# A change to a kernel

A Trainium2 kernel in raw Bass. Each change is traced through the code before it is run; then its result is given, and at the end why.

## The inputs

From the reference program:

~~~python
kernel_name = 'mk_recurrent_d1_jaxref_r8_1110f9'
~~~

The reference program's inputs, by name, type and shape:

~~~text
L0_attn_hidden_states: float32 [4, 512, 256]
L0_attn_qkv_w: float32 [3072, 256]
L0_attn_g_w: float32 [2048, 256]
L0_attn_b_w: float32 [16, 256]
L0_attn_gk_w: float32 [16, 256]
L0_attn_conv_w: float32 [3072, 4]
L0_attn_out_norm_w: float32 [128]
L0_attn_o_w: float32 [256, 2048]
L0_ffn_w1: float32 [704, 256]
L0_ffn_w2: float32 [704, 256]
L0_ffn_w3: float32 [256, 704]
~~~

## The kernel

This version passes the check below. Parts that the changes do not touch are left out, as marked.

~~~python
from contextlib import ExitStack
import concourse.bass as bass
from concourse import mybir
F32 = mybir.dt.float32
BF16 = mybir.dt.bfloat16
I32 = mybir.dt.int32
ALU = mybir.AluOpType
ACT = mybir.ActivationFunctionType
AX = mybir.AxisListType
P = 128
NB = 4
HG = 4
NC = 4
SEQ = NC * P
NG = 4
NI = NB * NG
D = 256
KD = D // P
F = 704
# ... lines 20 to 28 stand in the diff
C_END = C_TRI + P
C_EYE = C_END
C_DRAM = C_EYE + SEQ
AT = (0, 3, 1, 2)
STEPS = 31
class Count:
    def __init__(self, sem, per, step=1, start=0):
        self.sem, self.per, self.step, self.start = sem, per, step, start
    def after(self, n, k):
        return (n * self.per + k) * self.step + self.start
# ... lines 39 to 80 left out
def bodies(eng, name_, stages, before={}, after={}, last={}):
    def body(k, parity):
        for stage in ORDER[name_]:
# ... lines 84 to 90 left out
                stages[name](n, (parity + shift) % 2, j)
            elif n == NI and stage in after:
# ... lines 93 to 112 stand in the diff
        def sb(name, shape, dt=F32):
# ... lines 114 to 116 left out
        xnT = sb("xnT", [P, KD, NB * SEQ])
        acc = sb("acc", [P, NB * NC * D])
        cs = sb("cs", [P, C_ALL])
# ... lines 120 to 122 left out
        HX = sb("HX", [P, NC, P], BF16)
        GX = sb("GX", [P, NC, HG * P], BF16)
        eG, eGC, wK = sb("eG", [P, NI * 16]), sb("eGC", [P, NI * 16]), sb("wK", [P, NI * 16])
        wv = sb("wv", [P, 1])
        KT, Kn, Vn = two("KT", SEQ), two("Kn", SEQ), two("Vn", SEQ)
        QT, SG, BP, PT = two("QT", 4 * SEQ), two("SG", 4 * SEQ), two("BP", 4 * SEQ), two("PT", 4 * SEQ)
        rk, eq2, so = two("rk", NC), two("eq2", 16), two("so", 16)
        wk, sR, dec = two("wk", 16), two("sR", 16), two("dec", 16)
        T32, T64, U = sb("T32", [P, 2 * SEQ]), sb("T64", [P, 2 * SEQ]), two("U", 4 * SEQ)
        OB = sb("OB", [P, 4 * SEQ])
        wt = sb("wt", [P, 6, KD, P])
        wot = sb("wot", [P, HG, D])
        cwt = sb("cwt", [P, 6, 4])
        taps4 = sb("taps4", [P, 4 * SEQ])
        xr, cacc = ([taps4[:, (2 * a + j) * SEQ:(2 * a + j + 1) * SEQ] for j in range(2)] for a in range(2))
        th = two("th", SEQ)
        sqr = two("sqr", SEQ)
        VT = sb("VT", [P, SEQ])
        gr = sb("gr", [P, SEQ])
        gsb = VT
        X32, X64 = sb("X32", [P, SEQ]), sb("X64", [P, SEQ])
        RY = sb("RY", [P, SEQ])
# ... lines 145 to 151 stand in the diff
        bX, bZ, bO, bY, bS = banks[3:8]
        def sem(name):
            return ctx.enter_context(nc.semaphore(name))
        def heads(t, c=None):
            a = t[:, :] if c is None else t[:, c * SEQ:(c + 1) * SEQ]
            return a.rearrange("p (h t) -> p h t", h=HG)
        def halves(t, c, odd, w):
            a = t[:, c * SEQ:(c + 1) * SEQ] if not isinstance(t, bass.AP) else t
            return a.rearrange("p (g a u) -> p g a u", a=2, u=w)[:, :, odd, :]
# ... lines 161 to 203 stand in the diff
                pool.tensor_copy(cau[:, :], c0[:, C_CAU - C_ALL:C_CAU - C_ALL + P]).then_inc(s_init, 1)
                pool.tensor_copy(one3[:, :], c0[:, C_THREE - C_ALL:C_THREE - C_ALL + P]).then_inc(s_init, 1)
# ... lines 206 to 246 stand in the diff
        w12 = [SG[0][:, j * KD * FP // 2:(j + 1) * KD * FP // 2].bitcast(BF16).rearrange("p (k f) -> p k f", k=KD) for j in range(2)]
        parts = [t[:, :].bitcast(BF16).rearrange("p (k t) -> p k t", k=KD) for t in (QT[0], BP[0], PT[0])]
        sums, thr, nthr = sqr[0][:, 0:6], sqr[0][:, 16:19], sqr[0][:, 32:35]
        hid = [t[:, j * SEQ:(j + 1) * SEQ] for t in (QT[1], PT[1]) for j in range(3)]
# ... lines 251 to 263 left out
        def up_tanh(act, b, m):
            act.wait_ge(f_up, b * FM + m + 1)
            act.wait_ge(f_hid, b * FM + (m or 1))
            act.activation(th[m % 2][:, :], banks[3 + m % 2][:, :], ACT.Tanh, scale=0.5).then_inc(f_th, 1)
        def hidden(dve, b, m):
            dve.wait_ge(f_th, b * FM + m + 1)
# ... lines 270 to 284 stand in the diff
        def gate_weights(eng, n):
            wait(eng, C["proj"], n, 6)
            eng.dma_start(wt[:, 2:6], wa[n % NG, :, 6:NT]).then_inc(C["wg"].sem, 16)
        def taps(eng, n):
            wait(eng, C["conv"], n - 1, 18)
            eng.dma_start(cwt[:], cw[n % NG]).then_inc(C["cl"].sem, 16)
# ... lines 291 to 299 stand in the diff
        def wait_bank(pe, name, n):
# ... lines 301 to 330 left out
        with nc.Block() as block:
            @block.tensor
            def _(pe):
# ... lines 334 to 341 left out
                    mm.then_inc(C["proj"].sem, 1)
# ... lines 343 to 348 left out
                    mm.then_inc(C["grp"].sem, 1)
# ... lines 350 to 354 left out
                    mm.then_inc(C["gtp"].sem, 1)
# ... lines 356 to 370 left out
                    mm.then_inc(C["stat"].sem, 1)
# ... lines 372 to 378 left out
                    mm.then_inc(C["sqp"].sem, 1)
# ... lines 380 to 384 left out
                    pe.matmul(b[:, :], HX[:, c, :], GX[:, c, :], start=False, stop=True).then_inc(C["ep"].sem, 1)
                def row_g(n, p, c):
                    wait_bank(pe, f"QR{c}", n)
                    pe.matmul(bank(f"QR{c}")[:, :], one3[:, :], GX[:, c, :], start=True, stop=True).then_inc(C["qrp"].sem, 1)
# ... lines 389 to 392 left out
                              start=True, stop=True).then_inc(C["qkp"].sem, 1)
# ... lines 394 to 399 left out
                    mm.then_inc(C["otp"].sem, 1)
                def out_proj(n, p, c):
# ... lines 402 to 404 left out
                    for h in range(HG):
                        mm = pe.matmul(bank(f"OUT{c}")[:, 0:D], OT[c % 2][:, h * P:(h + 1) * P], wot[:, h, :],
                                       start=(h == 0), stop=(h == HG - 1))
                    mm.then_inc(C["outp"].sem, 1)
                def unit(t, u, w, lo, hi):
                    return t[:, u * w + lo:u * w + hi]
                def odd_blocks(t, u):
                    return t[:, u * P:u * P + P].rearrange("p (m a t) -> p m a t", m=2, a=2)[:, :, 1, :]
# ... lines 413 to 418 stand in the diff
                    mm.then_inc(C["x32"].sem, 1)
                def ld(n, p, c):
                    wait(pe, C["xe32"], n, c + 1)
                    wait(pe, C["uf"], n, c)
                    for j in range(8):
                        mm = pe.matmul(unit(bZ, j, 64, 0, 64)[0:64], unit(X32, j, 64, 0, 64), odd_blocks(U[p], 8 * c + j), start=True, stop=True)
                    mm.then_inc(C["z32"].sem, 1)
# ... lines 426 to 431 left out
                    mm.then_inc(C["x64"].sem, 1)
# ... lines 433 to 437 left out
                    mm.then_inc(C["z64"].sem, 1)
                def ra(n, p, c):
                    wait(pe, C["s"], n, c)
                    wait(pe, C["oe"], n, c)
                    if n == NI - 1 and c == 2:
# ... lines 443 to 446 left out
                        for j in range(2, 6):
                            pe.matmul(bZ[:, 2:3], ones, sums[:, j:j + 1], start=(j == 2), stop=(j == 5))
                    pe.matmul(bO[:, :], KT[p][:, c * P:(c + 1) * P], S[:, :], start=True, stop=True).then_inc(C["ks"].sem, 1)
                def rb(n, p, c):
                    if c:
# ... lines 452 to 457 stand in the diff
                        rhs = RY[:, h * P:(h + 1) * P] if c else Vn[p][:, 0:P]
                        mm = pe.matmul(bY[:, h * P:(h + 1) * P], heads(U[p], c)[:, h, :], rhs, start=True, stop=True)
                    mm.then_inc(C["y"].sem, 1)
# ... lines 461 to 466 stand in the diff
                        wait(pe, C["oe"], n, 0)
                    for h in range(HG):
                        if c:
                            pe.matmul(bO[:, h * P:(h + 1) * P], heads(QT[p], c)[:, h, :], S[:, h * P:(h + 1) * P],
                                      start=True, stop=False)
                        mm = pe.matmul(bO[:, h * P:(h + 1) * P], heads(PT[p], c)[:, h, :], RY[:, h * P:(h + 1) * P],
                                       start=(c == 0), stop=True)
                    mm.then_inc(C["o"].sem, 1)
                def rd(n, p, c):
                    wait(pe, C["kh"], n, c + 1)
# ... lines 477 to 501 stand in the diff
                    for m in ms:
                        up(pe, 0, m)
                pe.sem_inc(C["outp"].sem, 1)
                pe.sem_inc(f_dn, 1)
                bodies(pe, "pe", dict(
                    P=project, G=lambda n, p, t: project(n, p, t + 6), GR=gram, GT=gram_t,
# ... lines 508 to 514 stand in the diff
            def _(act):
# ... lines 516 to 522 left out
                                   scale=cwt[:, t, 3:4]).then_inc(C["raw"].sem, 1)
# ... lines 524 to 532 left out
                    act.activation(th[t % 2][:, :], cacc[t % 2][:, :], ACT.Tanh, scale=0.5).then_inc(C["th"].sem, 1)
# ... lines 534 to 541 left out
                    act.activation(th[h % 2][:, :], bank(f"G{h}")[:, :], ACT.Tanh, scale=0.5).then_inc(C["th"].sem, 1)
# ... lines 543 to 551 left out
                    last.then_inc(C["gh"].sem, 1)
# ... lines 553 to 568 left out
                    act.activation(gr[:, :], bank(f"QR{c}")[:, :], ACT.Exp).then_inc(C["eq"].sem, 1)
# ... lines 570 to 575 left out
                    act.mul(y[96:128, :, 1, :], x[0:32, :, 1, :], -1.0).then_inc(C["xe32"].sem, 1)
                def le(n, p, c):
                    wait(act, C["x64"], n, c + 1)
                    act.mul(X64[64:128, :], bX[64:128, :], -1.0).then_inc(C["xe64"].sem, 1)
# ... lines 580 to 582 left out
                    act.copy(u[0:64, :, 64:128], bZ[0:64, :].rearrange("p (j u) -> p j u", j=8)).then_inc(C["uf"].sem, 1)
# ... lines 584 to 586 left out
                    act.copy(RY[:, :], bY[:, :]).then_inc(C["ye"].sem, 1)
# ... lines 588 to 590 left out
                    act.copy(OB[:, c * SEQ:(c + 1) * SEQ], bO[:, :]).then_inc(C["oe"].sem, 1)
# ... lines 592 to 594 left out
                    act.activation(sqr[1][:, :], KT[p][:, :], ACT.Square).then_inc(C["sq"].sem, 1)
# ... lines 596 to 601 left out
                    act.activation(sqr[c % 2][:, :], QT[p][:, c * SEQ:(c + 1) * SEQ], ACT.Square).then_inc(C["sq"].sem, 1)
# ... lines 603 to 605 left out
                    act.activation(o2[:, :], OB[:, c * SEQ:(c + 1) * SEQ], ACT.Square).then_inc(C["o2"].sem, 1)
                def scale_out(n, p, c):
                    wait(act, C["nf"], n, 1)
                    for h in range(HG):
# ... lines 610 to 628 stand in the diff
                    for m in ms:
                        up_tanh(act, 0, m)
# ... lines 631 to 637 stand in the diff
            def _(dve):
                def tap(d):
                    def conv(n, p, t):
# ... lines 641 to 646 left out
                                                 ALU.mult, ALU.add).then_inc(C["conv"].sem, 1)
# ... lines 648 to 662 left out
                    dve.scalar_tensor_tensor(dst, a, 1.0, b, ALU.add, ALU.mult).then_inc(C["silu"].sem, 1)
# ... lines 664 to 667 left out
                                             ALU.add, ALU.mult).then_inc(C["gate"].sem, 1)
# ... lines 669 to 678 left out
                    last.then_inc(C["gr"].sem, 1)
                def stats_q(n, p, _):
                    wait(dve, C["sqp"], n, 4)
                    dve.tensor_scalar(eq2[p][:, :], bank("SQ0")[:, 0:16], OUT_EPS * P, OUT_EPS * P * 4e-6,
                                      ALU.mult, ALU.add).then_inc(C["nq"].sem, 1)
# ... lines 684 to 688 left out
                                             ALU.mult, ALU.mult).then_inc(C["pt"].sem, 1)
                def build_b(n, p, c):
# ... lines 691 to 695 left out
                    b, pt = blocks(heads(BP[p], c)), blocks(heads(PT[p], c))
                    g = blocks(gr[:, c * P:(c + 1) * P].unsqueeze(1).to_broadcast([P, HG, P]))
                    dve.tensor_tensor(b[:, :, 0:4:3, :], pt[:, :, 0:2, :], g[:, :, 0:2, :], ALU.mult)
# ... lines 699 to 704 stand in the diff
                    dve.transpose(t32[0:32, :, 0:32], u[0:32, :, 0:32]).then_inc(C["tt"].sem, 1)
                    dve.transpose(t32[64:96, :, 32:64], u[64:96, :, 64:96]).then_inc(C["tt"].sem, 1)
                    wait(dve, C["x64"], n - 1, 2)
                    dve.transpose(t64[0:32, :, 0:32], u[0:32, :, 0:32]).then_inc(C["tt"].sem, 1)
                    dve.transpose(t64[32:64, :, 32:64], u[32:64, :, 32:64]).then_inc(C["tt"].sem, 1)
# ... lines 710 to 716 left out
                    dve.tensor_copy(u[64:96, :, 96:128], z[32:64, :, 1, :]).then_inc(C["u64"].sem, 1)
# ... lines 718 to 729 left out
                    last.then_inc(C["rr"].sem, 1)
# ... lines 731 to 747 left out
                    dve.tensor_reduce(so[p][:, 4 * c:4 * c + 4], heads(o2), AX.X, ALU.add).then_inc(C["sr"].sem, 1)
# ... lines 749 to 752 left out
                    dve.scalar_tensor_tensor(fx[:, :], so[p][:, :], 1.0 / P, eq2[p][:, :], ALU.mult, ALU.add).then_inc(C["fx"].sem, 1)
                def gated(n, p, c):
# ... lines 755 to 757 left out
                    dve.scalar_tensor_tensor(heads(OT[c % 2]), bank(f"OT{c}")[:, :].rearrange("p (h t) -> p h t", h=HG),
                                             wv[:, 0:1], sg, ALU.mult, ALU.mult).then_inc(C["ot"].sem, 1)
                def add_out(n, p, c):
# ... lines 761 to 805 stand in the diff
                            dve.memset(sums, 0.0).then_inc(f_sum, 1)
                            dve.wait_ge(f_w, 16 * (2 + FM))
                            dve.wait_ge(f_sum, 1)
                        for j in js:
                            src = raw[j] if j < 2 else (KT[0], Kn[0])[j - 2][:, :] if j < 4 else w3[4]
# ... lines 811 to 814 left out
                def ternary(j):
                    def go():
# ... lines 817 to 824 left out
                        done = 2 + 2 * j + (j == 2)
                        dve.wait_ge(f_q, done)
                        for i, (dst, src, low, r) in enumerate(todo):
                            dve.tensor_scalar(low, src, nthr[0:r, j:j + 1], None, ALU.is_lt).then_inc(f_q, 1)
                            dve.wait_ge(f_q, done + 1 + 2 * i)
                            dve.scalar_tensor_tensor(dst, src, thr[0:r, j:j + 1], low, ALU.is_gt, ALU.subtract).then_inc(f_q, 1)
                    return go
                def pads():
# ... lines 833 to 838 stand in the diff
                    for m in ms:
                        hidden(dve, 0, m)
                dve.sem_inc(f_hid, 1)
# ... lines 842 to 848 stand in the diff
            def _(pool):
                def q_decay(n, p, c):
                    wait(pool, C["eq"], n, c)
# ... lines 852 to 854 left out
                    pool.tensor_tensor(q, q, gr[:, :], ALU.mult).then_inc(C["qt"].sem, 1)
                def invert_blocks(n, p, j):
# ... lines 857 to 860 left out
                    for s in range(*((0, 11), (11, 21), (21, STEPS))[j]):
# ... lines 862 to 866 left out
                        pool.tensor_tensor(t, col, row, ALU.mult).then_inc(sub.sem, 1)
                        wait(pool, sub, n, 2 * s + 1)
                        u = blkU[:, 0:r, s + 1:32]
# ... lines 870 to 875 stand in the diff
                    r, g = each(rk[p][:, :], HG), bass.ds(n * 16, 16)
                    def by(t):
                        return t.rearrange("p (c h) -> p c h", c=NC)
                    wait(pool, C["kn_"], n, 1)
                    pool.tensor_tensor(by(wk[p][:, :]), by(wK[:, g]), r, ALU.mult).then_inc(C["ks_"].sem, 1)
                    pool.tensor_tensor(by(sR[p][:, :]), by(eG[:, g]), r, ALU.mult).then_inc(C["ks_"].sem, 1)
                    pool.tensor_copy(dec[p][:, :], eGC[:, g]).then_inc(C["ks_"].sem, 1)
# ... lines 883 to 885 left out
                    pool.tensor_tensor(fo[:, :], fx[:, :], nhalf[:, :], ALU.pow).then_inc(C["nf"].sem, 1)
                def k_scaled(n, p, c):
                    wait(pool, C["ks_"], n, 3)
                    wait(pool, C["kn"], n, 1)
# ... lines 890 to 897 stand in the diff
                def out_weights(n):
                    wait(sp, C["outp"], n - 1, 4)
                    sp.dma_start(wot[:], wo[n % NG]).then_inc(C["wol"].sem, 16)
                def blocks_out(n, p):
                    wait(sp, C["bp"], n, 4)
                    for b in range(4):
                        src = BP[p][32 * b:32 * b + 32, :].rearrange("p (u t) -> p u t", t=P)[:, :, 32 * AT[b]:32 * AT[b] + 32]
                        dst = diag.rearrange("(b u) r t -> b r u t", b=4)[b]
                        sp.dma_start(dst, src).then_inc(C["dgw"].sem, 16)
                    wait(sp, C["sub"], n - 1, 2 * STEPS)
                    wait(sp, C["tuw"], n - 1, 1)
                    sp.dma_start(blkU[:], cst[:, C_EYE:C_EYE + SEQ].rearrange("p (r t) -> p r t", t=32)).then_inc(C["eye"].sem, 16)
                    wait(sp, C["dgw"], n, 4)
                    sp.dma_start(blkB[:], diag.rearrange("k r t -> k (r t)").unsqueeze(1).to_broadcast([64, 2, 1024])).then_inc(C["dgr"].sem, 16)
# ... lines 912 to 914 left out
                    sp.dma_start(tri_d, blkU[:]).then_inc(C["tuw"].sem, 16)
                    wait(sp, C["tuw"], n, 1)
                def place_inverses(n, p):
                    wait(sp, C["y"], n - 2, 4)
                    wait(sp, C["tt"], n - 2, 4)
                    for b in range(4):
                        for q in range(2):
# ... lines 922 to 938 stand in the diff
                    place_inverses(n, n % 2)
# ... lines 940 to 1035 left out
def kernel(**inputs):
# ... lines 1037 to 1048 left out
        "wa": tiles.reshape(NG, NT, P, KD, P).transpose(0, 4, 1, 3, 2),
# ... lines 1050 to 1058 left out
    args = {k[3:]: nc.dram_tensor(k, v.shape, mb.dt.from_np(v.dtype), kind="ExternalInput").ap() for k, v in arrays.items()}
    args["rows"] = nc.dram_tensor("rows", (4 * P, 3, P), BF16, kind="Internal").ap()
    args["diag"] = nc.dram_tensor("diag", (64, 32, 32), F32, kind="Internal").ap()
    args["tri_d"] = nc.dram_tensor("tri_d", (P, 16, 32), F32, kind="Internal").ap()
# ... lines 1063 to 1066 left out
~~~

## The check

Each version is built for the chip and then run in the instruction-level simulator with its race detector on. The run must end, and the outputs must be finite and agree with the reference within bounds. A version can fail by a data race, a semaphore race, a deadlock, NaN or inf, wrong values, a read of memory that it has not written, or a refusal by the build. The simulator fills memory that was never written with NaN and refuses most reads of bytes that still belong to an earlier tile.

## Change 1, to the kernel above

~~~diff
--- before.py
+++ after.py
@@ -20,9 +20,7 @@
 FM = 6
 FR = F - (FM - 1) * P
 NT = 2 * HG + 2
-RSQRT_SEED = float(0x5F3759DF)
 OUT_EPS = 1e-5
-NEWTON = 3
 C_ID, C_STR, C_ONES = 0, 128, 256
 C_ALL = 384
 C_CAU, C_IND, C_THREE, C_TRI = C_ALL, C_ALL + P, C_ALL + P + HG * P, C_ALL + (2 + HG) * P
@@ -93,20 +91,6 @@
                 after[stage]()
     for k in range(-1, NI + 1):
         body(k, k % 2)
-RSQRT_STEPS = 3 + 3 * NEWTON
-def rsqrt_steps(dve, sem, done, x, h, y, t):
-    dve.wait_ge(sem, done)
-    dve.tensor_scalar(h, x, -0.5, None, ALU.mult).then_inc(sem, 1)
-    dve.tensor_scalar(y.bitcast(I32), x.bitcast(I32), 1, None, ALU.arith_shift_right).then_inc(sem, 1)
-    dve.wait_ge(sem, done + 2)
-    dve.tensor_scalar(y.bitcast(I32), y.bitcast(I32), -1.0, RSQRT_SEED, ALU.mult, ALU.add).then_inc(sem, 1)
-    for i in range(NEWTON):
-        dve.wait_ge(sem, done + 3 + 3 * i)
-        dve.tensor_tensor(t, y, y, ALU.mult).then_inc(sem, 1)
-        dve.wait_ge(sem, done + 4 + 3 * i)
-        dve.tensor_tensor(t, t, h, ALU.mult).then_inc(sem, 1)
-        dve.wait_ge(sem, done + 5 + 3 * i)
-        dve.scalar_tensor_tensor(y, t, 1.5, y, ALU.add, ALU.mult).then_inc(sem, 1)
 def attention_kernel(nc, x, wa, cw, bgk, wo, onw, w1t, w2t, w3t, cst, rows, diag, tri_d, out):
     ctx = ExitStack()
     with ctx:
@@ -145,7 +129,6 @@
         S, o2 = sb("S", [P, SEQ]), sb("o2", [P, SEQ])
         Kh, OT = two("Kh", SEQ), two("OT", SEQ)
         blkB, blkU, blkt = sb("blkB", [P, 32, 32]), sb("blkU", [P, 16, 32]), sb("blkt", [P, 144])
-        newton = [sqr[0][:, 16 * j:16 * j + 16] for j in range(4)]
         kx, fx, fo = sb("kx", [P, NC]), sb("fx", [P, 16]), sb("fo", [P, 16])
         nhalf = sb("nhalf", [P, 16])
         banks = [ctx.enter_context(nc.psum_tensor(f"bank{j}", [P, 512], F32)) for j in range(8)]
@@ -161,43 +144,98 @@
         def each(v, n=P):
             return v.unsqueeze(2).to_broadcast([P, v.shape[1], n])
         ident = cs[:, C_ID:C_ID + P]
-        X = [QT[t // 8][:, (t % 8) * D:(t % 8 + 1) * D] for t in range(16)]
-        bst, mv = SG[0][:, 0:96], SG[0][:, 128:160]
-        zs, na, ez, spl = SG[0][:, 256:768], SG[0][:, 768:1280], SG[0][:, 1280:1792], SG[1][:, 0:512]
-        gl, lb, Gs, Hs, Ws = (SG[1][:, 512 + 256 * j:768 + 256 * j] for j in range(5))
-        rowf = BP[0][:, 0:512]
-        rest = BP[0][:, 512:1024]
-        rowp = BP[1][:, 0:768].bitcast(BF16).rearrange("p (q a t) -> p q a t", q=4, a=3)
-        c0 = PT[0][:, 0:C_END - C_ALL]
-        bgs = BP[1][:, 1024:1088].rearrange("p (k o) -> p k o", k=KD)
+        X = [(OB, PT[1])[t // 8][:, (t % 8) * D:(t % 8 + 1) * D] for t in range(16)]
+        SETS = ((0, 1), (1, 3))
+        bst, mv, vx, ry = (KT[1][:, lo:hi] for lo, hi in ((0, 96), (96, 128), (128, 144), (144, 160)))
+        c0, bgs = SG[1][:, 0:C_END - C_ALL], SG[1][:, C_END - C_ALL:C_END - C_ALL + 64].rearrange("p (k o) -> p k o", k=KD)
+        def scratch(t, at, *widths):
+            views = []
+            for w in widths:
+                views.append(t[:, at:at + w])
+                at += w
+            return views
+        sig = [scratch(QT[1], 1536, *(4 * [128])), scratch(QT[1], 0, *(4 * [384]))]
+        gates = [scratch(BP[1], 1344, 64, 64, 128, 64), scratch(SG[1], 960, 192, 192, 384, 192)]
+        rowf = [scratch(BP[1], 1664, 128, 128), scratch(BP[1], 0, 384, 384)]
+        rowp = [t.bitcast(BF16).rearrange("p (b a t) -> p b a t", a=3, t=P) for t in (SG[0][:, 0:192], BP[1][:, 768:1344])]
+        s_x, s_c, s_c0, s_bg = [sem(f"x_loaded{j}") for j in range(4)], sem("constants_loaded"), sem("first_constants_loaded"), sem("bgk_loaded")
+        s_init, s_late, s_ln, s_pow = sem("constants_cast"), sem("cleared_late"), sem("layernorm_steps"), sem("deviations_ready")
+        s_xt, s_xte, s_rows = sem("x_transposed"), sem("xT_copied"), sem("rows_stored")
+        s_z, s_zc, s_abs, s_exp, s_log = ([sem(f"{x}{j}") for j in range(2)] for x in ("z_ready", "z_steps", "abs_ready", "exp_ready", "log_ready"))
+        s_cum, s_g, s_w, s_rt, s_split = ([sem(f"{x}{j}") for j in range(2)] for x in ("cumsum_ready", "G_steps", "weights_ready", "rows_transposed", "split_steps"))
+        s_eg = [sem(f"decays_ready{j}") for j in range(2)]
+        LN = (0, 13)
+        def center(dve, j):
+            b0, nb = SETS[j]
+            ts, done = range(4 * b0, 4 * (b0 + nb)), LN[j]
+            for t in ts:
+                if t % 4 == 0:
+                    dve.wait_ge(s_x[t // 4], 16)
+                dve.bn_stats(bst[:, 6 * t:6 * t + 6], X[t]).then_inc(s_ln, 1)
+            for i, t in enumerate(ts):
+                dve.wait_ge(s_ln, done + i + 1)
+                dve.bn_aggr(mv[:, 2 * t:2 * t + 2], bst[:, 6 * t:6 * t + 6]).then_inc(s_ln, 1)
+            dve.wait_ge(s_ln, done + 8 * nb)
+            var = mv.rearrange("p (t a) -> p t a", a=2)[:, ts[0]:ts[-1] + 1, 1]
+            dve.tensor_scalar(vx[:, ts[0]:ts[-1] + 1], var, 1e-5, None, ALU.add).then_inc(s_ln, 1)
+        def deviations(pool, j):
+            b0, nb = SETS[j]
+            pool.wait_ge(s_ln, LN[j] + 8 * nb + 1)
+            ts = slice(4 * b0, 4 * (b0 + nb))
+            pool.tensor_tensor(ry[:, ts], vx[:, ts], nhalf[:, 0:4 * nb], ALU.pow).then_inc(s_pow, 1)
+        def scale_rows(dve, b):
+            dve.wait_ge(s_pow, 1 + (b > 0))
+            for t in range(4 * b, 4 * b + 4):
+                dve.tensor_scalar(X[t], X[t], mv[:, 2 * t:2 * t + 1], ry[:, t:t + 1], ALU.subtract, ALU.mult).then_inc(s_ln, 1)
+        def rows_scaled(b):
+            return 13 if b == 0 else 13 + 25 + 4 * b
+        def x_transposes(pe, b, to):
+            pe.wait_ge(s_ln, rows_scaled(b))
+            if b > 1:
+                pe.wait_ge(s_xte, 2 * b)
+            for kk in range(KD):
+                for j in range(4):
+                    mm = pe.transpose(to[kk][:, j * P:(j + 1) * P], X[4 * b + j][:, kk * P:(kk + 1) * P], ident)
+                mm.then_inc(s_xt, 1)
+        def x_copies(act, b, to):
+            for kk in range(KD):
+                act.wait_ge(s_xt, 2 * b + kk + 1)
+                act.copy(xnT[:, kk, b * SEQ:(b + 1) * SEQ], to[kk][:, :]).then_inc(s_xte, 1)
+        C = {name: Count(sem(name), per) for name, per in dict(
+            proj=NT, raw=6, conv=18, th=6 + HG, silu=6, sq=5, stat=1, sqp=4, nk=1, kn_=1, ks_=3, nq=1,
+            tkp=1, kn=1, tvp=1, vn=1, grp=1, gh=1, gtp=1, gr=1, ep=4, e=4, bp=4, qkp=4, pt=4, qrp=3, eq=3, qt=3,
+            gate=4, sub=2 * STEPS, tt=4, x32=2, xe32=2, z32=2, u64=2, x64=2, xe64=2, z64=2, uf=2,
+            ks=3, rr=3, y=4, ye=4, o=4, oe=4, su=3, s=3, kh=3, o2=4, sr=4, fx=1, nf=1, fs=4, otp=4, ot=4,
+            outp=4, acc=4).items()}
+        C["outp"].start = 1
+        for name, per in dict(wkv=1, wq=1, wg=1, cl=1, wol=1, rowl=2, dgw=4, dgr=1, eye=1, tuw=1, ur=8).items():
+            C[name] = Count(sem(name + "_dma"), per, 16)
         with nc.Block() as block:
-            s_x, s_c, s_bg, s_rows = [sem(f"x_loaded{j}") for j in range(4)], sem("constants_loaded"), sem("bgk_loaded"), sem("rows_stored")
-            s_init, s_ln, s_xt, s_xte = sem("constants_cast"), sem("layernorm_steps"), sem("x_transposed"), sem("xT_copied")
-            s_z, s_zc, s_abs, s_exp, s_log = sem("z_ready"), sem("z_steps"), sem("abs_ready"), sem("exp_ready"), sem("log_ready")
-            s_cum, s_g, s_w, s_rt, s_split = sem("cumsum_ready"), sem("G_steps"), sem("weights_ready"), sem("rows_transposed"), sem("split_steps")
-            s_eg = sem("decays_ready")
             @block.sync
             def _(sp):
                 xv = x.rearrange("(n t p) d -> n p t d", p=P, n=4)
-                for j in range(4):
-                    half = QT[j // 2][:, (j % 2) * 4 * D:(j % 2 + 1) * 4 * D]
+                def load_x(j):
+                    half = (OB, PT[1])[j // 2][:, (j % 2) * 4 * D:(j % 2 + 1) * 4 * D]
                     sp.dma_start(half.rearrange("p (t d) -> p t d", d=D), xv[j]).then_inc(s_x[j], 16)
+                load_x(0)
                 sp.dma_start(cs[:, :], cst[:, 0:C_ALL]).then_inc(s_c, 16)
-                sp.dma_start(c0, cst[:, C_ALL:C_END]).then_inc(s_c, 16)
                 sp.dma_start(bgs, bgk).then_inc(s_bg, 16)
                 sp.dma_start(wv[:, :], onw).then_inc(s_bg, 16)
+                for j in range(1, 4):
+                    load_x(j)
+                sp.dma_start(wt[:, 2:6], wa[0, :, 2:6]).then_inc(C["wq"].sem, 16)
+                sp.dma_start(wot[:], wo[0]).then_inc(C["wol"].sem, 16)
                 sp.wait_ge(s_bg, 32)
             @block.gpsimd
             def _(pool):
-                for t in (T32, X32, X64, HX, GX):
+                pool.memset(nhalf[:, :], -0.5).then_inc(s_init, 1)
+                pool.wait_ge(s_init, 1)
+                for t in (HX, GX, X32, X64, T32):
                     pool.memset(t[:], 0.0).then_inc(s_init, 1)
-                pool.memset(acc[:, :], 0.0).then_inc(s_init, 1)
-                pool.memset(T64[:, :], 0.0).then_inc(s_init, 1)
-                for t in U:
-                    pool.memset(t[:, :], 0.0).then_inc(s_init, 1)
-                pool.memset(nhalf[:, :], -0.5).then_inc(s_init, 1)
-                pool.wait_ge(s_c, 32)
-                pool.wait_ge(s_init, 10)
+                deviations(pool, 0)
+                pool.wait_ge(s_c, 16)
+                pool.wait_ge(s_c0, 16)
+                pool.wait_ge(s_init, 6)
                 for c in range(NC):
                     pool.tensor_copy(GX[:, c, :], c0[:, C_IND - C_ALL:C_IND - C_ALL + 512]).then_inc(s_init, 1)
                     pool.tensor_copy(HX[:, c, :], c0[:, C_THREE - C_ALL:C_THREE - C_ALL + P]).then_inc(s_init, 1)
@@ -206,41 +244,19 @@
                 pool.tensor_copy(idb[:, :], ident).then_inc(s_init, 1)
             @block.vector
             def _(dve):
-                for t in range(16):
-                    if t % 4 == 0:
-                        dve.wait_ge(s_x[t // 4], 16)
-                    dve.bn_stats(bst[:, 6 * t:6 * t + 6], X[t]).then_inc(s_ln, 1)
-                for t in range(16):
-                    dve.wait_ge(s_ln, t + 1)
-                    dve.bn_aggr(mv[:, 2 * t:2 * t + 2], bst[:, 6 * t:6 * t + 6]).then_inc(s_ln, 1)
-                dve.wait_ge(s_ln, 32)
-                var = mv.rearrange("p (t a) -> p t a", a=2)[:, :, 1]
-                tx, th_, ty, tt = (t[:, :] for t in newton)
-                dve.tensor_scalar(tx, var, 1e-5, None, ALU.add).then_inc(s_ln, 1)
-                rsqrt_steps(dve, s_ln, 33, tx, th_, ty, tt)
-                for t in range(16):
-                    if t == 0:
-                        dve.wait_ge(s_ln, 33 + RSQRT_STEPS)
-                    dve.tensor_scalar(X[t], X[t], mv[:, 2 * t:2 * t + 1], ty[:, t:t + 1],
-                                      ALU.subtract, ALU.mult).then_inc(s_ln, 1)
-                for q in range(8):
-                    if q % 2:
-                        dve.wait_ge(s_xt, q + 1)
-                        dve.tensor_copy(xnT[:, q // 4, (q % 4) * 512:(q % 4 + 1) * 512], banks[q][:, :]).then_inc(s_xte, 1)
+                center(dve, 0)
+                scale_rows(dve, 0)
+                center(dve, 1)
             @block.scalar
             def _(act):
-                for q in range(0, 8, 2):
-                    act.wait_ge(s_xt, q + 1)
-                    act.copy(xnT[:, q // 4, (q % 4) * 512:(q % 4 + 1) * 512], banks[q][:, :]).then_inc(s_xte, 1)
+                act.dma_start(c0, cst[:, C_ALL:C_END]).then_inc(s_c0, 16)
+                act.dma_start(wt[:, 0:2], wa[0, :, 0:2]).then_inc(C["wkv"].sem, 16)
+                act.dma_start(cwt[:], cw[0]).then_inc(C["cl"].sem, 16)
+                x_copies(act, 0, banks)
             @block.tensor
             def _(pe):
-                pe.wait_ge(s_c, 32)
-                for q in range(8):
-                    kk, tq = q // 4, q % 4
-                    pe.wait_ge(s_ln, 33 + RSQRT_STEPS + 4 * tq + 4)
-                    for j in range(4):
-                        mm = pe.transpose(banks[q][:, j * P:(j + 1) * P], X[4 * tq + j][:, kk * P:(kk + 1) * P], ident)
-                    mm.then_inc(s_xt, 1)
+                pe.wait_ge(s_c, 16)
+                x_transposes(pe, 0, banks)
         FP = FM * P
         raw = [U[0][:, 0:KD * F], wt[:].rearrange("p t k o -> p (t k o)")[:, 0:KD * F]]
         w3 = [t[:, j * D:(j + 1) * D] for t in (KT[0], Kn[0], Vn[0]) for j in range(2)]
@@ -270,15 +286,6 @@
             dve.wait_ge(f_dn, b * NC + 1)
             dve.scalar_tensor_tensor(hid[m], th[m % 2][:, :], 1.0, banks[6 + m % 2][:, :],
                                      ALU.add, ALU.mult).then_inc(f_hid, 1)
-        C = {name: Count(sem(name), per) for name, per in dict(
-            proj=NT, raw=6, conv=18, th=6 + HG, silu=6, sq=5, stat=1, sqp=4, nk=1, kn_=1, ks_=3, nq=1,
-            tkp=1, kn=1, tvp=1, vn=1, grp=1, gh=1, gtp=1, gr=1, ep=4, e=4, bp=4, qkp=4, pt=4, qrp=3, eq=3, qt=3,
-            gate=4, sub=2 * STEPS, tt=4, x32=2, xe32=2, z32=2, u64=2, x64=2, xe64=2, z64=2, uf=2,
-            ks=3, rr=3, y=4, ye=4, o=4, oe=4, su=3, s=3, kh=3, o2=4, sr=4, fx=1, nf=1, fs=4, otp=4, ot=4,
-            outp=4, acc=4).items()}
-        C["outp"].start = 1
-        for name, per in dict(wkv=1, wq=1, wg=1, cl=1, wol=1, rowl=2, dgw=4, dgr=1, eye=1, tuw=1, ur=8).items():
-            C[name] = Count(sem(name + "_dma"), per, 16)
         def weights(eng, n, name, lo, hi):
             wait(eng, C["proj"], n - 1, 2 if lo == 0 else NT)
             eng.dma_start(wt[:, lo:hi], wa[n % NG, :, lo:hi]).then_inc(C[name].sem, 16)
@@ -291,9 +298,12 @@
         def row_parts(eng, n):
             wait(eng, C["ep"], n - 1, 4)
             wait(eng, C["qrp"], n - 1, 3)
+            if n > 0 and n % NG == 0:
+                eng.wait_ge(s_rows, 64)
+            r = P * (n // NG) + 16 * (n % NG)
             eng.dma_start(GX[0:3].rearrange("p c (h t) -> p (c h) t", h=HG),
-                          rows[16 * n:16 * n + 16].rearrange("r a t -> a r t")).then_inc(C["rowl"].sem, 16)
-            eng.dma_start(HX[3:15], rows[256 + 16 * n:272 + 16 * n].rearrange("(c h) a t -> (h a) c t", h=HG)
+                          rows[r:r + 16].rearrange("r a t -> a r t")).then_inc(C["rowl"].sem, 16)
+            eng.dma_start(HX[3:15], rows[64 + r:80 + r].rearrange("(c h) a t -> (h a) c t", h=HG)
                           ).then_inc(C["rowl"].sem, 16)
         def bank(name):
             return banks[RING_AT[name] % BANKS]
@@ -413,6 +423,8 @@
                 def lc(n, p, c):
                     wait(pe, C["tt"], n, 2)
                     wait(pe, C["xe64"], n, c)
+                    if n == 0 and c == 0:
+                        pe.wait_ge(s_xte, 8)
                     for j in range(8):
                         mm = pe.matmul(unit(bX, j, 64, 0, 64)[0:64], unit(BP[p], 8 * c + j, P, 64, P), unit(T32, 8 * c + j, 64, 0, 64),
                                        start=True, stop=True)
@@ -452,6 +464,8 @@
                         wait(pe, C["rr"], n, c)
                     else:
                         wait(pe, C["vn"], n, 1)
+                    if n == 0 and c == 0:
+                        pe.wait_ge(s_split[1], 5)
                     wait(pe, C["uf"], n, c // 2 + 1)
                     wait(pe, C["ye"], n, c)
                     for h in range(HG):
@@ -461,6 +475,8 @@
                 def rc(n, p, c):
                     wait(pe, C["ye"], n, c + 1)
                     wait(pe, C["pt"], n, c + 1)
+                    if n == 0 and c == 0:
+                        pe.wait_ge(s_zc[1], 1)
                     if c:
                         wait(pe, C["qt"], n, c)
                     else:
@@ -477,25 +493,34 @@
                     wait(pe, C["ye"], n, c + 1)
                     if c == 0:
                         wait(pe, C["s"], n, 0)
+                    if n == 0 and c == 0:
+                        pe.wait_ge(s_w[1], 1)
+                        pe.wait_ge(s_eg[1], 4)
                     for h in range(HG):
                         mm = pe.matmul(bS[:, h * P:(h + 1) * P], Kh[c % 2][:, h * P:(h + 1) * P], RY[:, h * P:(h + 1) * P],
                                        start=True, stop=True)
                     mm.then_inc(C["su"].sem, 1)
-                def scalars():
-                    for t in range(16):
+                def scalars(j):
+                    b0, nb = SETS[j]
+                    at = (384, 0)[j]
+                    pe.wait_ge(s_xte, 2 * (b0 + nb))
+                    for t in range(4 * nb):
                         for kk in range(KD):
-                            mm = pe.matmul(bX[:, 32 * t:32 * t + 32], xnT[:, kk, t * P:(t + 1) * P], bgs[:, kk, :],
+                            q = 4 * b0 + t
+                            mm = pe.matmul(bO[:, at + 32 * t:at + 32 * t + 32], xnT[:, kk, q * P:(q + 1) * P], bgs[:, kk, :],
                                            start=(kk == 0), stop=(kk == KD - 1))
-                    mm.then_inc(s_z, 1)
-                def cumsums():
-                    pe.wait_ge(s_g, 8)
-                    pe.matmul(bZ[:, 0:256], c0[:, C_TRI - C_ALL:C_TRI - C_ALL + P], gl, start=True, stop=True)
-                    pe.matmul(bZ[:, 256:512], cs[:, C_ONES:C_ONES + P], gl, start=True, stop=True).then_inc(s_cum, 1)
-                def transpose_rows():
-                    pe.wait_ge(s_g, 10)
-                    for q, src in enumerate((Gs, Gs, Hs, Hs)):
-                        mm = pe.transpose(bO[:, q * P:(q + 1) * P], src[:, (q % 2) * P:(q % 2 + 1) * P], ident)
-                    mm.then_inc(s_rt, 1)
+                    mm.then_inc(s_z[j], 1)
+                def cumsums(j):
+                    w, at = 64 * SETS[j][1], (384, 0)[j]
+                    pe.wait_ge(s_g[j], 2 * SETS[j][1])
+                    pe.matmul(bS[:, at:at + w], c0[:, C_TRI - C_ALL:C_TRI - C_ALL + P], gates[j][0], start=True, stop=True)
+                    pe.matmul(bS[:, at + w:at + 2 * w], cs[:, C_ONES:C_ONES + P], gates[j][0], start=True, stop=True).then_inc(s_cum[j], 1)
+                def transpose_rows(j):
+                    nb, at = SETS[j][1], (384, 0)[j]
+                    pe.wait_ge(s_g[j], 2 * nb + 2)
+                    for q in range(nb):
+                        mm = pe.transpose(bY[:, at + q * P:at + (q + 1) * P], gates[j][2][:, q * P:(q + 1) * P], ident)
+                    mm.then_inc(s_rt[j], 1)
                 def first_ups(*ms):
                     if ms[0] == 0:
                         pe.wait_ge(f_q, 6)
@@ -508,7 +533,10 @@
                     TK=rows_of(KT, "silu", 1, "TK0", "tkp"), TV=rows_of(VT, "silu", 2, "TV0", "tvp"),
                     SK=stats_k, SQ=stats_q, E=exponent, QR=row_g, QK=qk, OT=out_t, OUT=out_proj,
                     Lc=lc, Ld=ld, Le=le, Lf=lf, Ra=ra, Rb=rb, Rc=rc, Rd=rd),
-                       before=dict(P0=scalars, P2=cumsums, SK=transpose_rows),
+                       before=dict(P0=lambda: scalars(0), P2=lambda: cumsums(0), SK=lambda: transpose_rows(0),
+                                   G0=lambda: x_transposes(pe, 1, (bX, bZ)), G1=lambda: x_transposes(pe, 2, (bX, bZ)),
+                                   SQ0=lambda: x_transposes(pe, 3, (bX, bZ)), SQ1=lambda: scalars(1), QK2=lambda: cumsums(1),
+                                   G2=lambda: transpose_rows(1)),
                        last=dict(OT0=lambda: first_ups(0, 1, 2), OT1=lambda: first_ups(3), OUT0=lambda: first_ups(4),
                                  OUT1=lambda: first_ups(5)))
             @block.scalar
@@ -610,19 +638,22 @@
                         o = OB[:, c * SEQ + h * P:c * SEQ + (h + 1) * P]
                         last = act.activation(o, o, ACT.Identity, scale=fo[:, 4 * c + h:4 * c + h + 1])
                     last.then_inc(C["fs"].sem, 1)
-                def softplus():
-                    act.wait_ge(s_abs, 1)
-                    act.activation(ez, na, ACT.Exp).then_inc(s_exp, 1)
-                    act.wait_ge(s_exp, 1)
-                    act.activation(ez, ez, ACT.Ln, bias=1.0).then_inc(s_log, 1)
-                def decays():
-                    act.wait_ge(s_cum, 1)
-                    act.activation(eG[:, :], bZ[:, 0:256], ACT.Exp).then_inc(s_eg, 1)
-                    act.activation(eGC[:, :], bZ[:, 256:512], ACT.Exp).then_inc(s_eg, 1)
-                    act.wait_ge(s_w, 1)
-                    act.activation(wK[:, :], Ws, ACT.Exp).then_inc(s_eg, 1)
-                    act.wait_ge(s_eg, 1)
-                    act.mul(eG[:, :], eG[:, :], -1.0).then_inc(s_eg, 1)
+                def softplus(j):
+                    _, na, ez, _ = sig[j]
+                    act.wait_ge(s_abs[j], 1)
+                    act.activation(ez, na, ACT.Exp).then_inc(s_exp[j], 1)
+                    act.wait_ge(s_exp[j], 1)
+                    act.activation(ez, ez, ACT.Ln, bias=1.0).then_inc(s_log[j], 1)
+                def decays(j):
+                    w, at = 64 * SETS[j][1], (384, 0)[j]
+                    g = slice(64 * SETS[j][0], 64 * SETS[j][0] + w)
+                    act.wait_ge(s_cum[j], 1)
+                    act.activation(eG[:, g], bS[:, at:at + w], ACT.Exp).then_inc(s_eg[j], 1)
+                    act.activation(eGC[:, g], bS[:, at + w:at + 2 * w], ACT.Exp).then_inc(s_eg[j], 1)
+                    act.wait_ge(s_w[j], 1)
+                    act.activation(wK[:, g], gates[j][3], ACT.Exp).then_inc(s_eg[j], 1)
+                    act.wait_ge(s_eg[j], 1)
+                    act.mul(eG[:, g], eG[:, g], -1.0).then_inc(s_eg[j], 1)
                 def first_tanhs(*ms):
                     if ms[0] == 0:
                         wait(act, C["gate"], NI - 1, HG)
@@ -631,7 +662,9 @@
                 bodies(act, "act", dict(
                     P=conv_start, H=silu_tanh, G=gate_tanh, GS=gram_scaled, TK=k_rows, TV=v_rows, E=decay,
                     SK=square_k, SQ=square_q, QR=row_decay, Lc=lc, Le=le, Lf=lf, Rb=rb, Rc=rc, Ro=square_o, FS=scale_out),
-                       before=dict(P0=softplus, H0=decays),
+                       before=dict(P0=lambda: softplus(0), H0=lambda: decays(0), SQ0=lambda: x_copies(act, 1, (bX, bZ)),
+                                   SQ1=lambda: x_copies(act, 2, (bX, bZ)), G1=lambda: x_copies(act, 3, (bX, bZ)),
+                                   SQ3=lambda: softplus(1), QR2=lambda: decays(1)),
                        last=dict(FS0=lambda: first_tanhs(0, 1), FS2=lambda: first_tanhs(2), FS3=lambda: first_tanhs(3)))
                 first_tanhs(4, 5)
             @block.vector
@@ -699,6 +732,8 @@
                     dve.tensor_tensor(b[:, :, 1:3, :], pt[:, :, 2:4, :], g[:, :, 2:4, :], ALU.mult).then_inc(C["bp"].sem, 1)
                 def lt(n, p, _):
                     wait(dve, C["ur"], n, 8)
+                    if n == 0:
+                        dve.wait_ge(s_late, 4)
                     wait(dve, C["x32"], n - 1, 2)
                     u = U[p][:, :].rearrange("p (u t) -> p u t", t=P)
                     t32, t64 = (t[:, :].rearrange("p (u t) -> p u t", t=64) for t in (T32, T64))
@@ -761,45 +796,58 @@
                     wait(dve, C["outp"], n, c + 1)
                     a = acc[:, bass.ds((n // NG) * (NC * D) + c * D, D)]
                     dve.tensor_tensor(a, bank(f"OUT{c}")[:, 0:D], a, ALU.add).then_inc(C["acc"].sem, 1)
-                def log_sigmoids():
-                    dve.wait_ge(s_z, 1)
-                    dve.tensor_copy(zs, bX[:, :]).then_inc(s_zc, 1)
-                    dve.wait_ge(s_zc, 1)
-                    dve.tensor_scalar(na, zs, -1.0, None, ALU.mult).then_inc(s_zc, 1)
-                    dve.wait_ge(s_zc, 2)
-                    dve.tensor_tensor(na, na, zs, ALU.min).then_inc(s_abs, 1)
-                    dve.wait_ge(s_log, 1)
-                    dve.scalar_tensor_tensor(spl, zs, 0.0, ez, ALU.min, ALU.subtract).then_inc(s_zc, 1)
-                    dve.wait_ge(s_zc, 3)
-                    sv = spl.rearrange("p (b c o) -> p b c o", b=NB, c=NC)
-                    for b in range(NB):
-                        for dst, o, f in ((gl, 0, 1.0 / 16.0), (lb, 16, 1.0)):
+                def log_sigmoids(j):
+                    (b0, nb), at = SETS[j], (384, 0)[j]
+                    zs, na, ez, spl = sig[j]
+                    dve.wait_ge(s_z[j], 1)
+                    dve.tensor_copy(zs, bO[:, at:at + 128 * nb]).then_inc(s_zc[j], 1)
+                    dve.wait_ge(s_zc[j], 1)
+                    dve.tensor_scalar(na, zs, -1.0, None, ALU.mult).then_inc(s_zc[j], 1)
+                    dve.wait_ge(s_zc[j], 2)
+                    dve.tensor_tensor(na, na, zs, ALU.min).then_inc(s_abs[j], 1)
+                def log_gates(j):
+                    nb = SETS[j][1]
+                    zs, na, ez, spl = sig[j]
+                    dve.wait_ge(s_log[j], 1)
+                    dve.scalar_tensor_tensor(spl, zs, 0.0, ez, ALU.min, ALU.subtract).then_inc(s_zc[j], 1)
+                    dve.wait_ge(s_zc[j], 3)
+                    sv = spl.rearrange("p (b c o) -> p b c o", b=nb, c=NC)
+                    for b in range(nb):
+                        for dst, o, f in ((gates[j][0], 0, 1.0 / 16.0), (gates[j][1], 16, 1.0)):
                             dve.tensor_scalar(dst[:, b * 64:(b + 1) * 64].rearrange("p (g c h) -> p g c h", g=NG, c=NC),
                                               sv[:, b, :, o:o + 16].rearrange("p c (g h) -> p g c h", g=NG),
-                                              f, None, ALU.mult).then_inc(s_g, 1)
-                def decays():
-                    dve.wait_ge(s_eg, 2)
-                    dve.wait_ge(s_g, 8)
-                    dve.tensor_copy(Gs, bZ[:, 0:256]).then_inc(s_g, 1)
-                    dve.tensor_tensor(Hs, lb, bZ[:, 0:256], ALU.subtract).then_inc(s_g, 1)
-                    dve.wait_ge(s_g, 10)
-                    dve.tensor_tensor(Ws, Hs, bZ[:, 256:512], ALU.add).then_inc(s_w, 1)
-                    dve.wait_ge(s_bg, 32)
-                    dve.tensor_scalar(wv[:, :], wv[:, :], 0.5, None, ALU.mult).then_inc(s_w, 1)
-                def row_splits():
-                    dve.wait_ge(s_rt, 1)
-                    rp = [rowp[:, :, a, :] for a in range(3)]
-                    rf = rowf.rearrange("p (q t) -> p q t", q=4)
-                    rr = rest.rearrange("p (q t) -> p q t", q=4)
-                    dve.tensor_copy(rp[0], bO[:, :].rearrange("p (q t) -> p q t", q=4)).then_inc(s_split, 1)
-                    dve.wait_ge(s_split, 1)
-                    dve.tensor_tensor(rf, bO[:, :].rearrange("p (q t) -> p q t", q=4), rp[0], ALU.subtract).then_inc(s_split, 1)
-                    dve.wait_ge(s_split, 2)
-                    dve.tensor_copy(rp[1], rf).then_inc(s_split, 1)
-                    dve.wait_ge(s_split, 3)
-                    dve.tensor_tensor(rr, rf, rp[1], ALU.subtract).then_inc(s_split, 1)
-                    dve.wait_ge(s_split, 4)
-                    dve.tensor_copy(rp[2], rr).then_inc(s_split, 1)
+                                              f, None, ALU.mult).then_inc(s_g[j], 1)
+                def decays(j):
+                    nb, at = SETS[j][1], (384, 0)[j]
+                    gl, lb, GH, Ws = gates[j]
+                    w = 64 * nb
+                    GH = GH.rearrange("p (b q u) -> p b q u", q=2, u=64)
+                    gsum = bS[:, at:at + w].rearrange("p (b u) -> p b u", u=64)
+                    lbv, Wv = (t.rearrange("p (b u) -> p b u", u=64) for t in (lb, Ws))
+                    dve.wait_ge(s_eg[j], 2)
+                    dve.wait_ge(s_g[j], 2 * nb)
+                    dve.tensor_copy(GH[:, :, 0], gsum).then_inc(s_g[j], 1)
+                    dve.tensor_tensor(GH[:, :, 1], lbv, gsum, ALU.subtract).then_inc(s_g[j], 1)
+                    dve.wait_ge(s_g[j], 2 * nb + 2)
+                    dve.tensor_tensor(Wv, GH[:, :, 1], bS[:, at + w:at + 2 * w].rearrange("p (b u) -> p b u", u=64), ALU.add).then_inc(s_w[j], 1)
+                    if j == 0:
+                        dve.wait_ge(s_bg, 32)
+                        dve.tensor_scalar(wv[:, :], wv[:, :], 0.5, None, ALU.mult).then_inc(s_w[0], 1)
+                def row_splits(j):
+                    nb, at = SETS[j][1], (384, 0)[j]
+                    dve.wait_ge(s_rt[j], 1)
+                    full = bY[:, at:at + P * nb].rearrange("p (b t) -> p b t", t=P)
+                    rp = [rowp[j][:, :, a, :] for a in range(3)]
+                    rf, rr = (t.rearrange("p (b t) -> p b t", t=P) for t in rowf[j])
+                    dve.tensor_copy(rp[0], full).then_inc(s_split[j], 1)
+                    dve.wait_ge(s_split[j], 1)
+                    dve.tensor_tensor(rf, full, rp[0], ALU.subtract).then_inc(s_split[j], 1)
+                    dve.wait_ge(s_split[j], 2)
+                    dve.tensor_copy(rp[1], rf).then_inc(s_split[j], 1)
+                    dve.wait_ge(s_split[j], 3)
+                    dve.tensor_tensor(rr, rf, rp[1], ALU.subtract).then_inc(s_split[j], 1)
+                    dve.wait_ge(s_split[j], 4)
+                    dve.tensor_copy(rp[2], rr).then_inc(s_split[j], 1)
                 def abs_sums(*js):
                     def go():
                         if js[0] == 0:
@@ -833,6 +881,9 @@
                     for w in w12:
                         dve.memset(w[:, :, F:FP], 0.0)
                 ffn = dict(H2=abs_sums(0), H3=abs_sums(1), H4=abs_sums(2, 3), H5=abs_sums(4), QK2=pads, QK3=ternary(0))
+                def sigmoids():
+                    log_sigmoids(0)
+                    log_gates(0)
                 def first_hiddens(*ms):
                     if ms[0] == 0:
                         ternary(2)()
@@ -842,7 +893,9 @@
                 bodies(dve, "dve", dict(
                     Ca=tap(1), Cb=tap(2), Cc=tap(3), H=silu, G=gate, SK=stats_k, GT=gram_cols, SQ=stats_q, QK=weigh,
                     BB=build_b, Lt=lt, Ld=ld, Ra=ra, Rd=rd, Rs=rs, FN=out_factor, OT=gated, OUT=add_out),
-                       before=dict(Ca0=log_sigmoids, Cc0=decays, Ca1=row_splits), after=ffn,
+                       before=dict(Ca0=sigmoids, Cc0=lambda: decays(0), Ca1=lambda: row_splits(0), Cc2=lambda: scale_rows(dve, 1),
+                                   Ca3=lambda: scale_rows(dve, 2), Cb3=lambda: scale_rows(dve, 3), SQ3=lambda: log_sigmoids(1),
+                                   QK2=lambda: log_gates(1), QK3=lambda: decays(1), G2=lambda: row_splits(1)), after=ffn,
                        last=dict(OT0=lambda: first_hiddens(0, 1), OT1=lambda: first_hiddens(2), OUT0=lambda: first_hiddens(3)))
                 first_hiddens(4, 5)
             @block.gpsimd
@@ -870,6 +923,10 @@
                         pool.tensor_tensor(u, u, t, ALU.subtract).then_inc(sub.sem, 1)
                 def norm_k(n, p, _):
                     wait(pool, C["nk"], n, 1)
+                    if n == 0:
+                        pool.wait_ge(s_eg[0], 4)
+                    if n == NG:
+                        pool.wait_ge(s_eg[1], 4)
                     wait(pool, C["rr"], n - 2, 3)
                     wait(pool, C["s"], n - 2, 3)
                     pool.tensor_tensor(rk[p][:, :], kx[:, :], nhalf[:, 0:NC], ALU.pow).then_inc(C["kn_"].sem, 1)
@@ -890,8 +947,13 @@
                     wait(pool, C["su"], n, c - 1 if c else 0)
                     k = Kn[p][:, c * P:(c + 1) * P].unsqueeze(1).to_broadcast([P, HG, P])
                     pool.tensor_tensor(heads(Kh[c % 2]), k, each(wk[p][:, 4 * c:4 * c + 4]), ALU.mult).then_inc(C["kh"].sem, 1)
+                def clear_late():
+                    deviations(pool, 1)
+                    for t in (*U, T64, acc):
+                        pool.memset(t[:, :], 0.0).then_inc(s_late, 1)
                 split_at = ("IV0", "IV1", "IV2", "QR1")
                 bodies(pool, "pool", dict(QR=q_decay, IV=invert_blocks, SK=norm_k, FN=norm_o, Rk=k_scaled),
+                       before=dict(SK=clear_late),
                        after={stage: split(pool, q) for q, stage in enumerate(split_at)})
             @block.sync
             def _(sp):
@@ -922,17 +984,17 @@
                             dst = U[p][32 * b + q:32 * b + 32:2, :].rearrange("p (u t) -> p u t", t=P)[:, :, 32 * b:32 * b + 32]
                             src = tri_d.rearrange("(b u q) r t -> b q r u t", b=4, q=2)[b, q]
                             sp.dma_start(dst, src).then_inc(C["ur"].sem, 16)
-                weights(sp, 0, "wkv", 0, 2)
-                taps(sp, 0)
-                weights(sp, 0, "wq", 2, 6)
-                out_weights(0)
-                for q in range(4):
-                    sp.wait_ge(s_split, 5)
-                    sp.dma_start(rows[q * P:(q + 1) * P], rowp[:, q]).then_inc(s_rows, 16)
-                sp.wait_ge(s_rows, 64)
+                sp.wait_ge(s_split[0], 5)
+                sp.dma_start(rows[0:P], rowp[0][:, 0]).then_inc(s_rows, 16)
+                sp.wait_ge(s_rows, 16)
                 row_parts(sp, 0)
                 for n in range(NI):
                     blocks_out(n, n % 2)
+                    if n == 0:
+                        sp.wait_ge(s_split[1], 5)
+                        for b in range(1, 4):
+                            sp.dma_start(rows[b * P:(b + 1) * P], rowp[1][:, b - 1]).then_inc(s_rows, 16)
+                        sp.wait_ge(s_late, 4)
                     if n >= 2:
                         out_weights(n - 1)
                     store_inverses(n)
~~~

### Trace

1. Hunks in order.
   - The Newton rsqrt constants, `rsqrt_steps` and `newton` are removed.
   - X moves to OB and PT[1]. Statistics move to KT[1], and `c0`/`bgs` to SG[1]. `sig` goes to QT[1]; `gates` to BP[1] and SG[1]; `rowf` to BP[1]; `rowp` to SG[0][:, 0:192] and BP[1][:, 768:1344]. The prologue semaphores become per set, and the C table moves up.
   - Block one handles batch 0 only, plus the statistics of set 1. Weight loads are issued there. Pool clears HX, GX, X32, X64 and T32 early.
   - `row_parts` gets new row indices and a wait on `s_rows` 64 at n = 4, 8, 12.
   - PE gains waits in lc, rb, rc and rd. `scalars`, `cumsums` and `transpose_rows` take j and use bO, bS and bY.
   - Act and DVE helpers take j and are placed by new `before` keys. Pool gains `clear_late` and the `s_eg` waits. SP stores the rows in two parts.

2. Do the `s_ln` counts meet? Set 0: 4 stats, 4 aggregates, wait 8, add gives 9. `deviations(0)` waits 0+8+1 = 9. Four scaled rows give 13, and `rows_scaled(0)` is 13. Set 1: 12 stats reach 25, 12 aggregates reach 37, the wait is 13+24 = 37, and the add gives 38. Pool waits for 38. Batches 1, 2 and 3 end at 42, 46 and 50, and 13+25+4b gives the same numbers.

3. Pool start: nhalf gives `s_init` 1, five memsets give 6, and the wait is 6. `nhalf[:, 0:12]` is wide enough for set 1. Both constant DMAs are awaited, each on its own semaphore.

4. Sizes. `c0` is 1280-384 = 896 columns and bgs ends at 960, where gates[1] starts; 192+192+384+192 ends at 1920. In BP[1], rowf[1] is 0:768 and rowp[1] is 768:1344 (576 words = 1152 bf16 = 3·3·128). gates[0] is 1344:1664, rowf[0] 1664:1920. sig[1] is 0:1536 of QT[1] and sig[0] is 1536:2048. No two overlap.

5. Are the transpose banks safe? Batch 1 uses bX and bZ. Batch 2 waits `s_xte` 4 and batch 3 waits 6. Act waits `s_xt` 2b+kk+1. The first lc waits `s_xte` 8, which also covers xnT for projections from n = 4. `scalars(1)` waits 8 as well.

6. bO: set 0 uses columns 384:512 and set 1 uses 0:384. Could PE write while DVE reads set 0? `scalars(1)` needs `s_xte` 8, which depends on rows DVE scaled after its copy of set 0 had been awaited through `s_zc[0]`. The first rc waits `s_zc[1]` 1. The start flag clears only bits, and each two-matmul group is finished before the next starts.

7. bS: DVE waits `s_eg[j]` 2 before it reads, so the Act reads are over. `cumsums(1)` waits `s_g[1]` 6, produced by DVE after its set 0 reads. The first rd waits `s_w[1]` 1 and `s_eg[1]` 4 (eG, eGC, wK, negation = 4). bY: rb waits `s_split[1]` 5, past both PSUM reads there.

8. Row layout: GH holds per batch 64 G columns then 64 H columns, so the transpose puts G in partitions 0:64 and H in 64:128. For n = 5, r = 128+16 = 144 and H starts at 208. For n = 15, r = 384+48 = 432 and H is 496:512, within the 512 rows.

9. Late clearing: U, T64 and acc give `s_late` 4. lt waits 4 at n = 0 before T64, and SP waits 4 before `place_inverses(0)` writes U[0]. norm_k waits `s_eg[0]` 4 at n = 0 and `s_eg[1]` 4 at n = 4, where columns 64 onward begin.

10. Is rowp[0] in SG[0] read out before `gate` of item 0 writes SG[0]? SP waits `s_rows` 16, then loads the row parts, and `rowl` leads to the exponent. Whether DVE reaches G0 only after something downstream of it depends on ORDER, which is left out. It stays open.

11. Who orders the reads of rowp[1]? SP issues `sp.dma_start(rows[b * P:(b + 1) * P], rowp[1][:, b - 1]).then_inc(s_rows, 16)` three times, bringing `s_rows` to 64. The next printed instruction is `sp.wait_ge(s_late, 4)`, which concerns Pool memsets. The only wait for 64 is inside `row_parts` under `n > 0 and n % NG == 0`, first met at n = 4.

12. Who overwrites those bytes? `build_b` writes `BP[p]`; for item 1, p = 1, and c = 1 and 2 cover columns 512:1536, which include 768:1344. The version before waited `s_rows` 64 in SP before `row_parts(0)`, so every later B block was behind all four stores. That wait is gone for three of them. For items 1, 2 and 3, `row_parts` skips the wait, so the chain rowl → exponent → decay → `build_b(1)` carries no completion of these stores.

13. Could queue order close it? Later SP DMAs complete and are awaited, `tuw` among them. The Trainium skill's DMA page says completion is not FIFO per issuing engine, although a later descriptor on one engine and queue implies that the earlier one has finished reading. The store of `tri_d` may therefore protect the bytes physically if it uses all the same engines. A race detector that follows semaphores sees DMA reads of BP[1] and DVE writes of BP[1] with no edge.

14. Stage keys such as DVE `SQ3` and the relative order of G1, SQ0, QK2 and G2 rest on ORDER, which is left out. With the natural order of PE G0, G1, SQ0, SQ1, QK2, G2, no cycle appears.

15. Weighing: the counts, banks and layouts close. The unawaited row stores against `build_b(1)` are the one gap the printed lines show, with SG[0] a second possible place. The forecast is a data race on BP[1], with real doubt because same-queue DMA order could be credited.

Verdict before the run: it fails with a data race (chance of passing: 46 in 100).

### Result

The version passed the check.

## Why change 1 passed

A near version deadlocked:

~~~text
DeadlockException: Deadlock detected!
simulate(): machine quiescent with 10 timeline(s) still parked — deadlock:
  Core 0: DVE waits for PE, PE waits for ACT, ACT waits for PL, PL waits for DVE.
  The program has branches, so an instruction said to be still to come may never run.
  Core 0: DVE is stuck at I-8988 (EventSemaphore, just before kernel.py:710): gtp (Sem154) is 0 and must be >= 1. PE I-253 (Matmult, kernel.py:364) would add 1, but comes 4 instructions after I-249, where PE is stuck; 15 more instructions would add to it.
[cut]
~~~

From that version to this one:

~~~diff
--- before.py
+++ after.py
@@ -181,5 +181,5 @@
         def deviations(pool, j):
             b0, nb = SETS[j]
-            pool.wait_ge(s_ln, LN[j] + 8 * nb + 1 + 4 * j)
+            pool.wait_ge(s_ln, LN[j] + 8 * nb + 1)
             ts = slice(4 * b0, 4 * (b0 + nb))
             pool.tensor_tensor(ry[:, ts], vx[:, ts], nhalf[:, 0:4 * nb], ALU.pow).then_inc(s_pow, 1)
@@ -536,5 +536,5 @@
                        before=dict(P0=lambda: scalars(0), P2=lambda: cumsums(0), SK=lambda: transpose_rows(0),
                                    G0=lambda: x_transposes(pe, 1, (bX, bZ)), G1=lambda: x_transposes(pe, 2, (bX, bZ)),
-                                   QK0=lambda: x_transposes(pe, 3, (bX, bZ)), SQ0=lambda: scalars(1), QK2=lambda: cumsums(1),
+                                   SQ0=lambda: x_transposes(pe, 3, (bX, bZ)), SQ1=lambda: scalars(1), QK2=lambda: cumsums(1),
                                    G2=lambda: transpose_rows(1)),
                        last=dict(OT0=lambda: first_ups(0, 1, 2), OT1=lambda: first_ups(3), OUT0=lambda: first_ups(4),
~~~

The tightest place is the handshake on `s_ln` and `s_pow` for set 1. `center(dve, 1)` runs from 13 through 12 statistics (25), 12 aggregates (37) and one add (38). Pool waits `LN[j] + 8 * nb + 1` = 13+24+1 = 38, which needs no row scaling of set 1, and then raises `s_pow` to 2. `scale_rows` for batch 1 waits for that 2 before it adds 39 to 42.

The near version added `4 * j`, so Pool waited for 42. The only increments from 38 to 42 come from `scale_rows(dve, 1)`, which itself waits for `s_pow` 2. That is a cycle under any stage order.

The message shows it met even earlier. Pool runs `clear_late` before its first `SK`, so `norm_k` never ran. "ACT waits for PL, PL waits for DVE" is likely ACT lacking the key factors, with Pool parked on `s_ln`. PE then lacks ACT's work and DVE stops on `gtp`. The message does not name Pool's semaphore, so that link is likely.

The rule comes from the code: a wait may count only increments that do not depend on what follows the wait.

On a chip. No chip run of this version is shown, and a pass in the simulator leaves that open.

The trace in hindsight. Step 13 and the forecast drawn from it in step 15 went wrong; steps 11 and 12 read the code correctly. The missing `s_rows` 64 wait before item 1 is real, but step 13 assumed that the detector credits semaphores alone. It had the closing fact in hand: the DMA page says that when a later descriptor in one SDMA engine's queue completes, an earlier one has finished reading, and only reads of `BP[1]` are at stake.

After the three stores SP issues `sp.dma_start(tri_d, blkU[:])` and executes `wait(sp, C["tuw"], n, 1)`. Both transfers have 128 partitions outermost, hence all 16 engines. SP then issues `place_inverses`, whose `ur` increments `lt` awaits. The likely chain to `build_b` of item 1 runs through this; its last link rests on the stage order. The 64 wait is for the data that these three stores put in `rows`, first read at n = 4, where it stands.

Step 2 rightly counted 38, but the last step did not name it as the point where a cycle threatened. Step 10 left `SG[0]` open; the pass shows no race there in the simulator.

To carry over. When a DMA store's wait is moved later and its source is reused, check whether a later awaited DMA on the same queue and the same engines already proves the reads finished. When a prologue is split between engines, recount each wait against increments that come before, not after, its own handshake.
